# A change to a kernel

A Trainium2 kernel in raw Bass. Each change is traced through the code before it is run; then its result is given, and at the end why.

## The inputs

From the reference program:

~~~python
kernel_name = 'mk_gnn_preln_d1_gnn_r64_40eea1'
~~~

The reference program's inputs, by name, type and shape:

~~~text
x: float32 [100000, 128]
src: int32 [25000]
dst: int32 [25000]
edge_attr_64: float32 [25000, 64]
L0_gnn_msg_w1: float32 [192, 128]
L0_gnn_msg_b1: float32 [128]
L0_gnn_msg_w2: float32 [128, 128]
L0_gnn_msg_b2: float32 [128]
L0_gnn_upd_w1: float32 [256, 128]
L0_gnn_upd_b1: float32 [128]
L0_gnn_upd_w2: float32 [128, 128]
L0_gnn_upd_b2: float32 [128]
~~~

## The kernel

This version passes the check below. Parts that the changes do not touch are left out, as marked.

~~~python
import concourse.bass as bass
from concourse import mybir
from concourse.alu_op_type import AluOpType as ALU
from contextlib import ExitStack
def bass_preln_gnn(
    nc: bass.Bass,
    x: bass.AP,
    src: bass.AP,
    dst: bass.AP,
    edge_attr: bass.AP,
    msg_w1: bass.AP,
    msg_b1: bass.AP,
# ... lines 13 to 19 left out
):
    f32 = mybir.dt.float32
    bf16 = mybir.dt.bfloat16
    i32 = mybir.dt.int32
    ACT = mybir.ActivationFunctionType
    AX = mybir.AxisListType
    NODES, D = x.shape
    EDGES, DE = edge_attr.shape
    EPS = 1e-5
    P = 128
    T = 16
    GN = P * T
    C = 4
    GE = P * C
    Q = T // 4
    G = -(-NODES // GN)
    LAST = G - 1
    R = 4
    TV = 9
    AHEAD = 2
    assert 2 * DE == P and C == 4 and T == 16 and 8 < TV < 12
    assert G == -(-EDGES // GE) and LAST % R == 0
    NODE_LAST = NODES - GN
    EDGE_LAST = EDGES - GE
    CARRY_LAST = EDGE_LAST - 1 - (LAST - 1) * GE
# ... lines 45 to 50 stand in the diff
    SW = EDGES // SB
    FLAT = 4 * SW + (4 + SB) * GE + 2
    assert SW * SB == EDGES
    ctx = ExitStack()
    with ctx:
        def sb(name, shape, dt=f32):
            return ctx.enter_context(nc.sbuf_tensor(name, shape, dt))
        def ps(name):
            return ctx.enter_context(nc.psum_tensor(name, [P, 512], f32))
        def sem(name):
            return ctx.enter_context(nc.semaphore(name))
        mask_dram = nc.dram_tensor("mask_dram", [G, GE], bf16, kind="Internal").ap()
        src_sorted = nc.dram_tensor("src_sorted", [EDGES, 1], i32, kind="Internal").ap()
        dst_sorted = nc.dram_tensor("dst_sorted", [EDGES, 1], i32, kind="Internal").ap()
        erow_dram = nc.dram_tensor("erow_dram", [G * GE, D], f32, kind="Internal").ap()
        attr_sorted = nc.dram_tensor("attr_sorted", [EDGES, DE], f32, kind="Internal").ap()
        W1a = sb("W1a", [D, D])
# ... lines 68 to 77 stand in the diff
        ident = sb("ident", [P, P])
        ones = sb("ones", [P, P])
        pad = sb("pad", [1, 2])
        xin = [sb(f"xin{s}", [P, T, D]) for s in range(R)]
        y = [sb(f"y{s}", [P, T, D]) for s in range(2)]
        hT = [sb(f"hT{s}", [D, 512]) for s in range(2)]
        uT = [sb(f"uT{q}", [D, 4, P]) for q in range(Q)]
        xs = [sb(f"xs{s}", [P, C, D]) for s in range(R)]
        xd = [sb(f"xd{s}", [P, C, D]) for s in range(R)]
        ys = [sb(f"ys{s}", [P, C, D]) for s in range(2)]
# ... lines 88 to 90 left out
        run = [sb(f"run{s}", [D, GE]) for s in range(2)]
        hsT, hdT, eaT = sb("hsT", [D, GE]), sb("hdT", [D, GE]), sb("eaT", [P, 2 * P])
        zT, ueT = sb("zT", [D, GE]), sb("ueT", [D, C, P])
# ... lines 94 to 101 left out
        DEXT = FLAT - GE - 2
        dext = flat[0:G, DEXT:DEXT + GE + 2].bitcast(i32)
        d_prev, d_cur, d_next = dext[:, 0:GE], dext[:, 1:GE + 1], dext[:, 2:GE + 2]
        srow = ueT[0:G, :, :].rearrange("g c p -> g (c p)").bitcast(i32)
        gidx = sb("gidx", [G, 1], i32)
# ... lines 107 to 118 stand in the diff
        skip = sb("skip", [P, 1])
        flags = sb("flags", [1, 2], i32)
        bT = [ps("bT0"), ps("bT1")]
# ... lines 122 to 127 stand in the diff
        s_store = [sem(f"s_store{s}") for s in range(R)]
        s_keep = [sem(f"s_keep{s}") for s in range(R)]
        s_scat = [sem(f"s_scat{s}") for s in range(R)]
        s_late, s_back = sem("s_late"), sem("s_back")
        s_w, s_dext, s_srow, s_mstore = sem("s_w"), sem("s_dext"), sem("s_srow"), sem("s_mstore")
        s_fill, s_ident, s_iota = sem("s_fill"), sem("s_ident"), sem("s_iota")
        s_idc, s_bad = sem("s_idc"), sem("s_bad")
        s_sorted_keys = sem("s_sorted_keys")
        s_flag_ps, s_flag = sem("s_flag_ps"), sem("s_flag")
        s_mrow, s_idf, s_idx_ps, s_idx = sem("s_mrow"), sem("s_idf"), sem("s_idx_ps"), sem("s_idx")
        s_w2t_ps, s_w2t, s_v_ps, s_v = sem("s_w2t_ps"), sem("s_w2t"), sem("s_v_ps"), sem("s_v")
        s_ln = sem("s_ln")
        s_root = sem("s_root")
        s_tiles_stats = sem("s_tiles_stats")
        s_y = sem("s_y")
        s_ye = sem("s_ye")
        s_y2, s_y3 = sem("s_y2"), sem("s_y3")
        s_c2 = sem("s_c2")
        p_hT, p_ea, p_hs, p_hd = sem("p_hT"), sem("p_ea"), sem("p_hs"), sem("p_hd")
        p_pre, p_z, p_m, p_out, p_oute = (sem(n) for n in ("p_pre", "p_z", "p_m", "p_out", "p_oute"))
# ... lines 148 to 153 stand in the diff
        dst_blk = flat[0:G, 0:SW].bitcast(i32)
        pos_blk = flat[0:G, SW:2 * SW]
        cmp_a, cmp_b = flat[0:G, 2 * SW:3 * SW], flat[0:G, 3 * SW:4 * SW]
        base_f = 4 * SW
        own = flat[0:G, base_f:base_f + GE]
        own_b = flat[0:G, base_f + GE:base_f + 2 * GE]
# ... lines 160 to 165 stand in the diff
        def filled(i, k, slots):
            return (R // slots) * i + k // slots + 1
        def node_rows(t, base):
            return t[bass.ds(base, GN), :].rearrange("(p t) d -> p t d", t=T)
        def attr_rows(t, base):
            return t[bass.ds(base, GE), :].rearrange("(c p) d -> p c d", c=C)
        def col(v):
            return v.rearrange("(n a) -> n a", a=1)
        W_LOADS = 13 * 16
        block = ctx.enter_context(nc.Block())
        @block.sync
        def _(sp):
# ... lines 178 to 194 stand in the diff
                for b in range(SB):
                    if b:
                        sp.wait_ge(r_step, 4 * GE * b)
                    sp.dma_start(dst_blk, dst[b * SW:(b + 1) * SW].partition_broadcast(G)).then_inc(r_blk, 16)
                sp.wait_ge(r_rank, 1)
                def attr_column(c):
                    rest = edge_attr[0:LAST * GE, :].rearrange("(g n) d -> g n d", n=GE)[:, c, :]
                    sp.dma_start(attr_row[0:LAST, :], rest).then_inc(r_row, 16)
                    sp.dma_start(attr_row[LAST:G, :], edge_attr[bass.ds(c + EDGE_LAST, 1), :]).then_inc(r_row, 16)
                attr_column(0)
                with sp.Fori(1, GE) as c:
                    sp.wait_ge(r_scat, c * 48)
                    attr_column(c)
# ... lines 208 to 220 stand in the diff
            def load_edges(g, base, s):
                m = mask_dram[bass.ds(g, 1), :].rearrange("a n -> (a n)")
                sp.dma_start(mask[s][:, :], m.partition_broadcast(P)).then_inc(s_ea[s], 16)
                with sp.If(unsorted != 0):
                    sp.dma_start(ea[s][:, :, :], attr_rows(attr_sorted, base)).then_inc(s_ea[s], 16)
                with sp.If(unsorted == 0):
# ... lines 227 to 229 left out
            def keep_rows(g, s):
                sp.wait_ge(v_oute, g + 1)
                sp.dma_start(erow_dram[bass.ds(g * GE, GE), :].rearrange("(p c) d -> p c d", c=C),
                             xd[s][:, :, :]).then_inc(s_keep[s], 16)
# ... lines 234 to 262 left out
            for k in range(R):
                step(LAST // R - 1, k)
            last_step()
            for k in range(R):
                sp.wait_ge(s_keep[k], 16 * (LAST // R))
                sp.wait_ge(s_store[k], 16 * (LAST // R + Q * (k == 0)))
        @block.gpsimd
        def _(pool):
            def carry_wait(n=0):
                pool.tensor_tensor(out=pad[:, n:n + 1], in0=ident[0:1, 0:1], in1=ident[0:1, 0:1], op=ALU.add)
# ... lines 273 to 284 stand in the diff
                pool.iota(pos_blk, pattern=[[1, SW]], base=0, channel_multiplier=0,
                          allow_small_or_imprecise_dtypes=True).then_inc(r_iota, 1)
                pool.iota(own, pattern=[[1, GE]], base=0, channel_multiplier=0,
                          allow_small_or_imprecise_dtypes=True).then_inc(r_iota, 1)
                pool.wait_ge(r_rank, 1)
                pool.wait_ge(s_srow, 32)
                with pool.Fori(0, GE) as c:
                    pool.wait_ge(r_row, (c + 1) * 32)
                    pool.tensor_copy(rank_col, rank[:, bass.ds(c, 1)]).then_inc(r_col, 1)
                    pool.tensor_copy(src_col, srow[:, bass.ds(c, 1)]).then_inc(r_col, 1)
                    pool.tensor_copy(dst_col, dext[:, bass.ds(c + 1, 1)]).then_inc(r_col, 1)
                    pool.wait_ge(r_col, 3 * (c + 1))
                    carry_wait()
                    off = bass.IndirectOffsetOnAxis(rank_col, 0)
                    pool.indirect_dma_start(attr_sorted, off, attr_row, None).then_inc(r_scat, 16)
                    pool.indirect_dma_start(src_sorted, off, src_col, None).then_inc(r_scat, 16)
# ... lines 301 to 306 stand in the diff
                                            bass.IndirectOffsetOnAxis(in_idx[:, g, n, c:c + 1], 0)).then_inc(s_src[g % R], 16)
            def scatter(g, table):
# ... lines 309 to 319 stand in the diff
                    if old >= 0:
                        pool.wait_ge(s_ye, 2 * old + 1)
                    gather(0, xs[n % R], n)
                    if old >= 0:
# ... lines 324 to 329 stand in the diff
                    scatter(g - 1, row_idx)
            pool.wait_ge(v_oute, G)
            pool.wait_ge(s_store[LAST % R], 16 * (LAST // R + Q))
# ... lines 333 to 345 stand in the diff
                    pool.wait_ge(s_back, 16 * (g + 1))
                    pool.wait_ge(s_oi, g + 1)
                    carry_wait()
                    for c in range(C):
                        pool.indirect_dma_start(out, bass.IndirectOffsetOnAxis(o_idx[:, c:c + 1], 0), xd[0][:, c, :], None,
# ... lines 351 to 364 stand in the diff
                        last.then_inc(s_y3, 1)
            def norm_edges(s, r, js):
                for j in js:
                    t, tile, k = (xs[r], ys, j) if j < C else (xd[r], yd, j - C)
                    last = nc.scalar.activation(tile[s][:, k, :], t[:, k, :], ACT.Identity,
# ... lines 370 to 382 stand in the diff
                nc.scalar.activation(st_root[:, j], st_v[:, j], ACT.Sqrt).then_inc(s_root, 1)
            root(0, slice(0, T))
            act.wait_ge(s_w2t_ps, 1)
# ... lines 386 to 398 stand in the diff
            def evac_u(g, k):
                act.wait_ge(p_pre, Q * g + k + 1)
                nc.scalar.activation(uT[k][:, :, :].rearrange("d c p -> d (c p)"), bP[0][:, :], ACT.Relu,
                                     bias=c1[:, 0:1]).then_inc(a_u, 1)
            def group(i, k):
                g, s = R * i + k, k % 2
                more = not isinstance(g, int) or g < LAST
                act.wait_ge(p_hT, Q * g + 2)
                relu_scaled(hT[1][:, :], bT[1][:, :]).then_inc(a_hT, 1)
                act.wait_ge(p_ea, g + 1)
                nc.scalar.activation(eaT[:, :], bM[:, 0:2 * P], ACT.Copy).then_inc(a_ea, 1)
                act.wait_ge(p_hs, g + 1)
                relu_scaled(hsT[:, :], bT[0][:, :]).then_inc(a_hs, 1)
# ... lines 412 to 430 left out
                nc.scalar.activation(ueT[:, :, :].rearrange("d c p -> d (c p)"), run[s][:, :], ACT.Relu,
                                     bias=c1[:, 0:1]).then_inc(a_ue, 1)
                if more:
                    act.wait_ge(s_ln, LN * (g + 3))
                    norm_edges(1 - s, (k + 1) % R, range(0, C))
                evac_u(g, 3)
                if more:
                    norm_edges(1 - s, (k + 1) % R, range(C, NE))
                    act.wait_ge(p_hT, Q * g + 5)
                    relu_scaled(hT[0][:, :], bT[0][:, :]).then_inc(a_hT, 1)
                    norm_tiles(1 - s, (k + 1) % R, range(TV, T - 4))
            for g in range(G):
# ... lines 443 to 531 stand in the diff
                V_.tensor_tensor(out=st_dif[:, j], in0=st[:, j, 1], in1=st[:, j, 4], op=ALU.subtract).then_inc(s_ln, 1)
                V_.scalar_tensor_tensor(out=st_q[:, j], in0=st[:, j, 2], scalar=float(D) * EPS, in1=st[:, j, 5],
                                        op0=ALU.add, op1=ALU.add).then_inc(s_ln, 1)
                V_.tensor_tensor(out=st_sum[:, j], in0=st[:, j, 1], in1=st[:, j, 4], op=ALU.add).then_inc(s_ln, 1)
                dve.wait_ge(s_ln, n + 1)
                V_.tensor_tensor(out=st_dd[:, j], in0=st_dif[:, j], in1=st_dif[:, j], op=ALU.mult).then_inc(s_ln, 1)
                dve.wait_ge(s_ln, n + 3)
                V_.tensor_scalar(mean[s][:, j], st_sum[:, j], 0.5, None, ALU.mult).then_inc(s_ln, 1)
                dve.wait_ge(s_ln, n + 4)
                V_.scalar_tensor_tensor(out=st_v[:, j], in0=st_dd[:, j], scalar=float(D) / 4, in1=st_q[:, j],
                                        op0=ALU.mult, op1=ALU.add).then_inc(s_ln, 1)
# ... lines 543 to 568 left out
            def norm(g, r, q, start=None):
                s = r % 2
                start = 4 * q if start is None else start
                for k in range(start, min(4 * q + 4, TV)):
                    last = norm_tile(s, r, k)
                last.then_inc(s_y, 1)
            dense_tiles = slice(0, T)
            dve.wait_ge(s_x[0], 16)
            stats(0, range(T)).then_inc(s_tiles_stats, 1)
            ln_variance(0, 0, dense_tiles)
            ln_inverse(0, dense_tiles)
            ln_newton1(0, dense_tiles)
# ... lines 581 to 589 stand in the diff
            ln_variance(1, 0, edge_tiles)
            ln_inverse(1, edge_tiles)
# ... lines 592 to 624 stand in the diff
                    dve.wait_ge((s_y2, s_y3)[q - 2], g + 1)
                o = xin[r][:, 4 * q:4 * q + 4, :].rearrange("p t d -> p (t d)")
                V_.tensor_tensor(out=o, in0=bO[q % 2][:, :], in1=o, op=ALU.add).then_inc(v_out, 1)
            def group(i, k):
                g, s = R * i + k, k % 2
                more = not isinstance(g, int) or g < LAST
                if more:
                    nxt = (k + 1) % R
                    dve.wait_ge(s_x[nxt], 16 * filled(i, k + 1, R))
                    dve.wait_ge(s_ln, LN * (g + 2))
                    stats(nxt, range(T)).then_inc(s_tiles_stats, 1)
                    dve.wait_ge(s_src[nxt], 2 * C * 16 * filled(i, k + 1, R))
                    stats(nxt, range(T, NT)).then_inc(s_tiles_stats, 1)
# ... lines 638 to 655 left out
                if more:
                    ln_rstd(g + 2, 1 - s)
                    wait(dve, p_hT, Q * g)
                    dve.wait_ge(s_ln, LN * (g + 3) - 2)
                    norm_tile(1 - s, (k + 1) % R, 0)
                    ln_starts(g + 2, 1 - s, g + 1)
                    norm_tile(1 - s, (k + 1) % R, 1)
# ... lines 663 to 668 stand in the diff
                add_out(g, k % R, 2)
                if not more:
                    add_out(g, k % R, 3)
                dve.wait_ge(p_oute, g + 1)
                o = xd[k % R][:, :, :]
# ... lines 674 to 701 stand in the diff
                return last
            def quarter(s, q):
                return [y[s][:, k, :] for k in range(4 * q, 4 * q + 4)]
            def update(g, k, h):
                pe.wait_ge(a_hT, Q * g + k + 1)
# ... lines 707 to 724 stand in the diff
                pe.wait_ge(s_y, (Q - 1) * g + 2)
                wait(pe, a_hT, Q * g)
                pe.wait_ge(s_ea[s], 32 * filled(i, k, 2))
                wait(pe, v_run, g)
                transposed(bT[1], quarter(s, 1)).then_inc(p_hT, 1)
                transposed(bM, [ea[s][:, c:c + 2, :].rearrange("p c d -> p (c d)") for c in range(0, C, 2)]).then_inc(p_ea, 1)
                wait(pe, a_u, Q * g)
                update(g, 0, hT[0])
                pe.wait_ge(s_ye, 2 * g + 1)
                pe.wait_ge(a_hT, Q * g + 1)
                transposed(bT[0], [ys[s][:, c, :] for c in range(C)]).then_inc(p_hs, 1)
                pe.wait_ge(s_y, (Q - 1) * g + 3)
# ... lines 737 to 740 left out
                wait(pe, a_z, g)
                for h in range(2):
                    mm(bP[1][:, :].rearrange("d (j h p) -> d j h p", j=2, h=2)[:, :, h, :], W1b[h][:, :],
                       eaT[:, :].rearrange("d (j p) -> d j p", j=2), start=h == 0, stop=False)
                pe.wait_ge(a_hs, g + 1)
                mm(bP[1][:, :], W1a[:, :], hsT[:, :], start=False, stop=True).then_inc(p_z, 1)
                pe.wait_ge(a_u, Q * g + 1)
                update(g, 1, hT[1])
                pe.wait_ge(s_ye, 2 * g + 2)
                transposed(bT[0], [yd[s][:, c, :] for c in range(C)]).then_inc(p_hd, 1)
                wait(pe, v_out, Q * g)
# ... lines 752 to 758 stand in the diff
                pe.wait_ge(a_hd, g + 1)
# ... lines 760 to 765 stand in the diff
                output(bO[1], uT[1]).then_inc(p_out, 1)
                pe.wait_ge(v_out, Q * g + 1)
                bias(bO[0], g)
                pe.wait_ge(a_u, Q * g + 3)
                update(g, 3, hT[1])
                output(bO[0], uT[2]).then_inc(p_out, 1)
                if more:
                    pe.wait_ge(s_y, (Q - 1) * g + 4)
# ... lines 774 to 779 stand in the diff
                if more:
                    update_edges()
                pe.wait_ge(v_out, Q * g + 2)
                bias(bO[1], g)
                pe.wait_ge(a_u, Q * g + 4)
                output(bO[1], uT[3]).then_inc(p_out, 1)
# ... lines 786 to 807 left out
~~~

## The check

Each version is built for the chip and then run in the instruction-level simulator with its race detector on. The run must end, and the outputs must be finite and agree with the reference within bounds. A version can fail by a data race, a semaphore race, a deadlock, NaN or inf, wrong values, a read of memory that it has not written, or a refusal by the build. The simulator fills memory that was never written with NaN and refuses most reads of bytes that still belong to an earlier tile.

## Change 1, to the kernel above

~~~diff
--- before.py
+++ after.py
@@ -45,6 +45,8 @@
     FAR = 1 << 20
     SQD = float(D) ** 0.5
     NT = T + 2 * C
+    NB = 65
+    FIRST = 2 * AHEAD * C
     LN = 12
     NE = 6
     SB = 10
@@ -68,10 +70,10 @@
         W1b = [sb(f"W1b{h}", [P, D]) for h in range(2)]
         W2, W2T, U1b, V = sb("W2", [D, D]), sb("W2T", [D, D]), sb("U1b", [D, D]), sb("V", [D, D])
         U1a, U2 = sb("U1a", [D, D]), sb("U2", [D, D])
-        b1, b2, c1 = sb("b1", [D, 1]), sb("b2", [D, 3]), sb("c1", [D, 1])
-        c2 = sb("c2", [3, 2 * D])
-        c2_hi, c2_mid, c2_lo = (sb(n, [3, 2 * D], bf16) for n in ("c2_hi", "c2_mid", "c2_lo"))
-        c2_rest, c2_rest2, c2_sum, c2_sum2 = (sb(n, [3, 2 * D]) for n in ("c2_rest", "c2_rest2", "c2_sum", "c2_sum2"))
+        b1, b2, c1 = sb("b1", [D, 1]), sb("b2", [D, NB]), sb("c1", [D, 1])
+        c2 = sb("c2", [P, 2 * D])
+        c2_hi, c2_mid, c2_lo = (sb(n, [NB, 2 * D], bf16) for n in ("c2_hi", "c2_mid", "c2_lo"))
+        c2_rest, c2_rest2 = (sb(n, [NB, 2 * D]) for n in ("c2_rest", "c2_rest2"))
         c2_parts = sb("c2_parts", [P, 4, D], bf16)
         vb_parts = sb("vb_parts", [P, D], bf16)
         ones_b = sb("ones_b", [P, GE], bf16)
@@ -107,12 +109,14 @@
         bound = sb("bound", [G, 1])
         lastg = sb("lastg", [G, 1])
         far_flag = sb("far_flag", [G, 1])
-        sf, df, wf = hsT[0:G, :], hdT[0:G, :], zT[0:G, :]
-        same_next, bad, first = (uT[n][0:G, :, :].rearrange("g c p -> g (c p)") for n in range(1, Q))
+        dkey = hdT[0:G, :]
+        raw = run[0][0:FIRST, 0:P].bitcast(i32)
+        rawf = run[0][0:FIRST, P:2 * P]
         bad_sum = sb("bad_sum", [G, 2])
         mrow = sb("mrow", [G, GE], bf16)
         in_idx, out_idx = sb("in_idx", [P, G, 2, C], i32), sb("out_idx", [P, G, C], i32)
         starts = sb("starts", [P, G, C])
+        first_idx = sb("first_idx", [P, 2, AHEAD, C], i32)
         row_idx = sb("row_idx", [P, G, C], i32)
         o_idx = sb("o_idx", [P, C], i32)
         rank_col, src_col, dst_col = (o_idx[0:G, n:n + 1] for n in range(3))
@@ -122,6 +126,7 @@
         bP = [ps("bP0"), ps("bP1")]
         bO = [ps("bO0"), ps("bO1")]
         bM, bE = ps("bM"), ps("bE")
+        late_ps = bE[:, C * G:C * G + 1]
         s_x = [sem(f"s_x{s}") for s in range(R)]
         s_ea = [sem(f"s_ea{s}") for s in range(2)]
         s_src = [sem(f"s_src{s}") for s in range(R)]
@@ -148,6 +153,8 @@
         a_hT, a_ea, a_hs, a_hd, a_u, a_z, a_ue = (sem(n) for n in ("a_hT", "a_ea", "a_hs", "a_hd", "a_u", "a_z", "a_ue"))
         v_run, v_out, v_oute = sem("v_run"), sem("v_out"), sem("v_oute")
         v_init = sem("v_init")
+        s_raw, s_rawf, s_first_ps, s_first = sem("s_raw"), sem("s_rawf"), sem("s_first_ps"), sem("s_first")
+        s_again, s_gathered, s_zero = sem("s_again"), sem("s_gathered"), sem("s_zero")
         r_blk, r_step, r_rank, r_row, r_scat, r_dma = (sem(n) for n in ("r_blk", "r_step", "r_rank", "r_row", "r_scat", "r_dma"))
         r_iota, r_col = sem("r_iota"), sem("r_col")
         s_skip, s_oi = sem("s_skip"), sem("s_oi")
@@ -160,6 +167,7 @@
         part = flat[0:G, base_f + 2 * GE:base_f + 2 * GE + SB * GE].rearrange("p (b c) -> p b c", b=SB)
         rank = flat[0:G, base_f + (2 + SB) * GE:base_f + (3 + SB) * GE].bitcast(i32)
         attr_row = cmp_a[:, 0:DE]
+        sf, df, wf, same_next, bad, first = (part[:, n, :] for n in range(6))
         def wait(eng, s, count):
             if not (isinstance(count, int) and count <= 0):
                 eng.wait_ge(s, count)
@@ -178,17 +186,21 @@
             def load_x(base, s):
                 sp.dma_start(xin[s][:, :, :], node_rows(x, base)).then_inc(s_x[s], 16)
             def load_keys(d):
-                mid = bass.AP(tensor=d.tensor, offset=d.offset + GE - 1, ap=[[GE, LAST - 1], [1, GE + 2]])
-                sp.dma_start(dext[1:LAST, :], mid).then_inc(s_dext, 16)
+                for a, b in ((1, 33), (33, LAST)):
+                    mid = bass.AP(tensor=d.tensor, offset=d.offset + a * GE - 1, ap=[[GE, b - a], [1, GE + 2]])
+                    sp.dma_start(dext[a:b, :], mid).then_inc(s_dext, 16)
                 sp.dma_start(dext[0:1, 1:GE + 2], d[0:GE + 1].rearrange("(a n) -> a n", a=1)).then_inc(s_dext, 16)
                 sp.dma_start(dext[LAST:G, 0:GE + 1], d[EDGE_LAST - 1:EDGES].rearrange("(a n) -> a n", a=1)).then_inc(s_dext, 16)
             def load_src(v):
                 sp.dma_start(srow[0:LAST, :], v[0:LAST * GE].rearrange("(g n) -> g n", n=GE)).then_inc(s_srow, 16)
                 sp.dma_start(srow[LAST:G, :], v[EDGE_LAST:EDGES].rearrange("(g n) -> g n", n=GE)).then_inc(s_srow, 16)
+            for n, d in enumerate((src, dst)):
+                sp.dma_start(raw[n * AHEAD * C:(n + 1) * AHEAD * C, :],
+                             d[0:AHEAD * GE].rearrange("(m p) -> m p", p=P)).then_inc(s_raw, 16)
             sp.wait_ge(s_fill, 2)
             load_keys(dst)
+            load_x(0, 0)
             load_src(src)
-            load_x(0, 0)
             sp.wait_ge(s_flag, 1)
             unsorted = sp.value_load(flags[0:1, 0:1])
             with sp.If(unsorted != 0):
@@ -208,13 +220,16 @@
                 sp.wait_ge(r_scat, GE * 48)
                 load_keys(dst_sorted.rearrange("n a -> (n a)"))
                 load_src(src_sorted.rearrange("n a -> (n a)"))
-                sp.wait_ge(s_dext, 96)
+                sp.wait_ge(s_dext, 128)
                 sp.wait_ge(s_srow, 64)
-            sp.wait_ge(s_dext, 48)
+            sp.wait_ge(s_dext, 64)
             sp.wait_ge(s_srow, 32)
             sp.sem_inc(s_sorted_keys, 1)
             load_x(GN, 1)
             load_x(2 * GN, 2)
+            with sp.If(unsorted != 0):
+                sp.wait_ge(s_again, AHEAD * 2 * C * 16)
+            sp.sem_inc(s_gathered, 1)
             sp.wait_ge(s_mrow, 1)
             sp.dma_start(mask_dram, mrow[:, :]).then_inc(s_mstore, 16)
             sp.wait_ge(s_mstore, 16)
@@ -273,12 +288,34 @@
             pool.memset(dext[:, 0:1], -1).then_inc(s_fill, 1)
             pool.memset(dext[:, GE + 1:GE + 2], FAR).then_inc(s_fill, 1)
             pool.iota(gidx[:, :], pattern=[[0, 1]], base=0, channel_multiplier=1).then_inc(s_iota, 1)
+            pool.memset(b2[:, :], 0.0).then_inc(s_zero, 1)
             pool.memset(ident[:, :], 0.0).then_inc(s_ident, 1)
             pool.memset(ones[:, :], 1.0).then_inc(s_ident, 1)
             pool.wait_ge(s_ident, 2)
             pool.affine_select(out=ident[:, :], in_=ident[:, :], compare_op=ALU.not_equal, fill=1.0,
                                base=0, pattern=[[-1, P]], channel_multiplier=1).then_inc(s_ident, 1)
             pool.wait_ge(s_ident, 3)
+            def first_gather(g):
+                for n, t in enumerate((xs[g], xd[g])):
+                    for c in range(C):
+                        pool.indirect_dma_start(t[:, c, :], None, x,
+                                                bass.IndirectOffsetOnAxis(first_idx[:, n, g, c:c + 1], 0)).then_inc(s_src[g], 16)
+            def split_biases():
+                pool.wait_ge(s_w, W_LOADS)
+                pool.wait_ge(s_v, 2)
+                pool.tensor_copy(c2_hi[:, :], c2[0:NB, :]).then_inc(s_c2, 1)
+                pool.wait_ge(s_c2, 1)
+                pool.tensor_tensor(out=c2_rest[:, :], in0=c2[0:NB, :], in1=c2_hi[:, :], op=ALU.subtract).then_inc(s_c2, 1)
+                pool.wait_ge(s_c2, 2)
+                pool.tensor_copy(c2_mid[:, :], c2_rest[:, :]).then_inc(s_c2, 1)
+                pool.wait_ge(s_c2, 3)
+                pool.tensor_tensor(out=c2_rest2[:, :], in0=c2_rest[:, :], in1=c2_mid[:, :], op=ALU.subtract).then_inc(s_c2, 1)
+                pool.wait_ge(s_c2, 4)
+                pool.tensor_copy(c2_lo[:, :], c2_rest2[:, :]).then_inc(s_c2, 1)
+            pool.wait_ge(s_first, 1)
+            first_gather(0)
+            split_biases()
+            first_gather(1)
             pool.wait_ge(s_flag, 1)
             unsorted = pool.value_load(flags[0:1, 0:1])
             with pool.If(unsorted != 0):
@@ -301,6 +338,13 @@
                     pool.indirect_dma_start(dst_sorted, off, dst_col, None).then_inc(r_scat, 16)
                     pool.wait_ge(r_scat, (c + 1) * 48)
                     carry_wait(1)
+                pool.wait_ge(s_idx, 3)
+                for g in range(AHEAD):
+                    pool.wait_ge(s_src[g], 2 * C * 16)
+                    for n, t in enumerate((xs[g], xd[g])):
+                        for c in range(C):
+                            pool.indirect_dma_start(t[:, c, :], None, x,
+                                                    bass.IndirectOffsetOnAxis(in_idx[:, g, n, c:c + 1], 0)).then_inc(s_again, 16)
             def gather(n, t, g):
                 for c in range(C):
                     pool.indirect_dma_start(t[:, c, :], None, x,
@@ -309,11 +353,7 @@
                 for c in range(C):
                     pool.indirect_dma_start(out, bass.IndirectOffsetOnAxis(table[:, g, c:c + 1], 0), xd[g % R][:, c, :], None,
                                             bounds_check=NODES - 1, oob_is_err=False).then_inc(s_scat[g % R], 16)
-            pool.wait_ge(s_idx, 2)
-            for g in range(AHEAD):
-                gather(0, xs[g % R], g)
-                gather(1, xd[g % R], g)
-            pool.wait_ge(s_idx, 5)
+            pool.wait_ge(s_idx, 3)
             for g in range(G):
                 n, old = g + AHEAD, g + AHEAD - R
                 if n < G:
@@ -324,6 +364,10 @@
                         pool.wait_ge(s_scat[n % R], 16 * C * (old // R + 1))
                         pool.wait_ge(s_keep[n % R], 16 * (old // R + 1))
                     gather(1, xd[n % R], n)
+                if g == 1:
+                    pool.wait_ge(s_idx, 5)
+                    pool.wait_ge(s_flag, 2)
+                    late = pool.value_load(flags[0:1, 1:2])
                 if g > 0:
                     pool.wait_ge(v_oute, g)
                     pool.wait_ge(s_store[(g - 1) % R], 16 * ((g - 1) // R + 1))
@@ -333,13 +377,10 @@
             for k in range(R):
                 pool.wait_ge(s_scat[k], 16 * C * (LAST // R))
             scatter(LAST, out_idx)
-            for k in range(R):
-                pool.wait_ge(s_scat[k], 16 * C * (LAST // R + (k == 0)))
-            pool.wait_ge(s_flag, 2)
-            late = pool.value_load(flags[0:1, 1:2])
             with pool.If(late != 0):
                 for k in range(R):
                     pool.wait_ge(s_keep[k], 16 * (LAST // R))
+                    pool.wait_ge(s_scat[k], 16 * C * (LAST // R + (k == 0)))
                 with pool.Fori(0, LAST) as g:
                     pool.tensor_copy(o_idx[:, :], out_idx[:, g, :]).then_inc(s_oi, 1)
                     pool.dma_start(xd[0][:, :, :], erow_dram[bass.ds(g * GE, GE), :].rearrange("(p c) d -> p c d", c=C)).then_inc(s_back, 16)
@@ -351,14 +392,18 @@
                                                 bounds_check=NODES - 1, oob_is_err=False).then_inc(s_late, 16)
                     pool.wait_ge(s_late, 16 * C * (g + 1))
                     carry_wait(1)
+            for k in range(R):
+                pool.wait_ge(s_scat[k], 16 * C * (LAST // R + (k == 0)))
         @block.scalar
         def _(act):
             def relu_scaled(o, i):
                 return nc.scalar.activation(o, i, ACT.Relu, scale=SQD)
-            def norm_tiles(s, r, js):
+            def norm_tiles(s, r, js, first=False):
                 for j in js:
                     last = nc.scalar.activation(y[s][:, j, :], xin[r][:, j, :], ACT.Identity,
                                                 scale=rstd[s][:, j:j + 1], bias=shift[s][:, j:j + 1])
+                    if first and j in (3, 7, TV - 1):
+                        last.then_inc(s_y, 1)
                     if j == 3 * T // 4 - 1:
                         last.then_inc(s_y2, 1)
                     if j == T - 1:
@@ -370,13 +415,12 @@
                                                 scale=rstd[s][:, T + j:T + j + 1], bias=shift[s][:, T + j:T + j + 1])
                     if k == C - 1:
                         last.then_inc(s_ye, 1)
-            act.wait_ge(s_dext, 48)
-            act.wait_ge(v_init, 4)
-            for t, v in ((W2[:, :], msg_w2), (U1b[:, :], upd_w1[D:2 * D, :]), (b2[:, 0:1], col(msg_b2)), (b2[:, 1:2], col(msg_b2)),
-                         (b2[:, 2:3], col(msg_b2)), (b1[:, :], col(msg_b1)), (c1[:, :], col(upd_b1)),
+            act.wait_ge(s_zero, 1)
+            act.wait_ge(v_init, 2)
+            for t, v in ((W2[:, :], msg_w2), (U1b[:, :], upd_w1[D:2 * D, :]), (b2[:, 0:1], col(msg_b2)), (b2[:, 32:33], col(msg_b2)),
+                         (b2[:, 64:65], col(msg_b2)), (U1a[:, :], upd_w1[0:D, :]), (c1[:, :], col(upd_b1)),
                          (W1a[:, :], msg_w1[0:D, :]), (W1b[0][0:DE, :], msg_w1[D:D + DE, :]), (W1b[1][DE:P, :], msg_w1[D:D + DE, :]),
-                         (U1a[:, :], upd_w1[0:D, :]), (U2[:, :], upd_w2),
-                         (c2[:, 0:D], upd_b2.partition_broadcast(3))):
+                         (b1[:, :], col(msg_b1)), (U2[:, :], upd_w2), (c2[:, 0:D], upd_b2.partition_broadcast(P))):
                 act.dma_start(t, v).then_inc(s_w, 16)
             def root(chain, j=slice(0, NT)):
                 act.wait_ge(s_ln, LN * chain + 6)
@@ -386,13 +430,20 @@
             nc.scalar.activation(W2T[:, :], bM[:, 0:D], ACT.Copy).then_inc(s_w2t, 1)
             act.wait_ge(s_v_ps, 1)
             nc.scalar.activation(V[:, :], bE[:, 0:D], ACT.Copy).then_inc(s_v, 1)
-            nc.scalar.activation(c2[:, D:2 * D], bE[0:3, D:2 * D], ACT.Copy).then_inc(s_v, 1)
+            nc.scalar.activation(c2[0:NB, D:2 * D], bE[0:NB, D:2 * D], ACT.Copy).then_inc(s_v, 1)
             act.wait_ge(s_v, 2)
             act.wait_ge(s_w, W_LOADS)
+            act.wait_ge(s_ln, LN)
+            norm_tiles(0, 0, range(0, T // 2), True)
             act.wait_ge(p_hT, 1)
             relu_scaled(hT[0][:, :], bT[0][:, :]).then_inc(a_hT, 1)
-            act.wait_ge(s_ln, LN)
-            norm_tiles(0, 0, range(TV, T - 4))
+            norm_tiles(0, 0, range(T // 2, T - 4), True)
+            act.wait_ge(v_init, 5)
+            act.wait_ge(s_c2, 5)
+            for row, t in ((0, c2_hi), (32, c2_mid), (64, c2_lo)):
+                nc.scalar.activation(vb_parts[row:row + 1, :], t[row:row + 1, D:2 * D], ACT.Copy).then_inc(s_c2, 1)
+                nc.scalar.activation(c2_parts[row:row + 1, :, :], t[row:row + 1, 0:D].rearrange("p (a d) -> p a d", a=1)
+                                     .to_broadcast([1, 4, D]), ACT.Copy).then_inc(s_c2, 1)
             root(1, slice(T, NT))
             act.wait_ge(s_ln, 2 * LN)
             norm_edges(0, 0, range(NE))
@@ -443,89 +494,29 @@
                 group(g // R, g % R)
         @block.vector
         def _(dve):
-            nc.vector.memset(run[1][:, :], 0.0).then_inc(v_init, 1)
-            nc.vector.memset(ones_b[:, :], 1.0).then_inc(v_init, 1)
             for h in range(2):
                 nc.vector.memset(W1b[h][:, :], 0.0).then_inc(v_init, 1)
+            nc.vector.memset(ones_b[:, :], 1.0).then_inc(v_init, 1)
+            nc.vector.memset(vb_parts[:, :], 0.0).then_inc(v_init, 1)
+            dve.wait_ge(s_raw, 32)
+            nc.vector.tensor_copy(rawf, raw).then_inc(s_rawf, 1)
             nc.vector.memset(c2_parts[:, :, :], 0.0).then_inc(v_init, 1)
-            nc.vector.memset(vb_parts[:, :], 0.0).then_inc(v_init, 1)
+            dve.wait_ge(s_first_ps, 1)
+            nc.vector.tensor_copy(first_idx[:, :, :, :].rearrange("p n g c -> p (n g c)"), bT[1][:, 0:FIRST]).then_inc(s_first, 1)
+            nc.vector.memset(run[1][:, :], 0.0).then_inc(v_init, 1)
             def stats(r, js):
                 for j in js:
                     t, k = (xin[r], j) if j < T else (xs[r], j - T) if j < T + C else (xd[r], j - T - C)
                     last = nc.vector.bn_stats(st[:, j, :], t[:, k, :])
                 return last
-            dve.wait_ge(s_dext, 48)
+            dve.wait_ge(s_dext, 64)
             dve.wait_ge(s_fill, 2)
             nc.vector.tensor_tensor(out=bad, in0=d_cur, in1=d_next, op=ALU.is_gt).then_inc(s_idc, 1)
             dve.wait_ge(s_idc, 1)
             nc.vector.reduce_sum(bad_sum[:, 0:1], bad, axis=AX.X).then_inc(s_bad, 1)
             dve.wait_ge(s_flag_ps, 1)
             nc.vector.tensor_copy(flags[0:1, 0:1], bE[0:1, 0:1]).then_inc(s_flag, 1)
-            dve.wait_ge(s_flag, 1)
-            unsorted = dve.value_load(flags[0:1, 0:1])
-            with dve.If(unsorted != 0):
-                dve.wait_ge(r_iota, 2)
-                dve.wait_ge(s_iota, 1)
-                nc.vector.tensor_copy(df[:, :], d_cur).then_inc(r_dma, 1)
-                nc.vector.tensor_scalar(bound[:, :], gidx[:, :], float(GE), float(EDGE_LAST), ALU.mult, ALU.min).then_inc(r_dma, 1)
-                dve.wait_ge(r_dma, 2)
-                nc.vector.tensor_scalar(own, own, bound[:, 0:1], None, ALU.add).then_inc(r_dma, 1)
-                dve.wait_ge(r_dma, 3)
-                for b in range(SB):
-                    dve.wait_ge(r_blk, 16 * (b + 1))
-                    nc.vector.tensor_scalar(own_b, own, float(b * SW), None, ALU.subtract).then_inc(r_dma, 1)
-                    dve.wait_ge(r_dma, b + 4)
-                    def count_column(c):
-                        n = c * 4 + b * 4 * GE
-                        wait(dve, r_step, n)
-                        nc.vector.tensor_scalar(cmp_a, dst_blk, df[:, bass.ds(c, 1)], 32768.0, ALU.subtract, ALU.mult).then_inc(r_step, 1)
-                        dve.wait_ge(r_step, n + 1)
-                        nc.vector.scalar_tensor_tensor(out=cmp_b, in0=cmp_a, scalar=own_b[:, bass.ds(c, 1)], in1=pos_blk,
-                                                       op0=ALU.subtract, op1=ALU.add).then_inc(r_step, 1)
-                        dve.wait_ge(r_step, n + 2)
-                        nc.vector.tensor_scalar(cmp_a, cmp_b, 0.0, None, ALU.is_lt).then_inc(r_step, 1)
-                        dve.wait_ge(r_step, n + 3)
-                        nc.vector.reduce_sum(part[:, b, bass.ds(c, 1)], cmp_a, axis=AX.X).then_inc(r_step, 1)
-                    count_column(0)
-                    with dve.Fori(1, GE) as c:
-                        count_column(c)
-                    dve.wait_ge(r_step, (b + 1) * 4 * GE)
-                nc.vector.reduce_sum(own_b, part.rearrange("p b c -> p c b"), axis=AX.X).then_inc(r_dma, 1)
-                dve.wait_ge(r_dma, SB + 4)
-                nc.vector.tensor_copy(rank, own_b).then_inc(r_rank, 1)
-            dve.wait_ge(s_sorted_keys, 1)
-            dve.wait_ge(s_iota, 1)
             V_ = nc.vector
-            V_.tensor_copy(sf[:, :], srow[:, :]).then_inc(s_idf, 1)
-            V_.tensor_copy(df[:, :], d_cur).then_inc(s_idf, 1)
-            V_.tensor_tensor(out=same_next, in0=d_cur, in1=d_next, op=ALU.is_equal).then_inc(s_idc, 1)
-            V_.tensor_tensor(out=mrow[:, :], in0=d_cur, in1=d_prev, op=ALU.is_equal).then_inc(s_mrow, 1)
-            def index_table(n, t, bank):
-                dve.wait_ge(s_idx_ps, n + 1)
-                V_.tensor_copy(t.rearrange("p g c -> p c g"),
-                               bank[:, 0:C * G].rearrange("p (c g) -> p c g", c=C)).then_inc(s_idx, 1)
-            index_table(0, in_idx[:, :, 0, :], bT[0])
-            index_table(1, in_idx[:, :, 1, :], bT[1])
-            V_.tensor_scalar(bound[:, :], gidx[:, :], float(GN), float(GN), ALU.mult, ALU.add).then_inc(s_idc, 1)
-            V_.tensor_scalar(lastg[:, :], gidx[:, :], float(LAST), float(FAR), ALU.is_equal, ALU.mult).then_inc(s_idc, 1)
-            dve.wait_ge(s_idc, 4)
-            V_.tensor_scalar(bound[:, :], bound[:, :], float(NODE_LAST), lastg[:, 0:1], ALU.min, ALU.add).then_inc(s_idc, 1)
-            dve.wait_ge(s_idf, 2)
-            V_.scalar_tensor_tensor(out=wf[:, :], in0=same_next, scalar=float(FAR), in1=df[:, :],
-                                    op0=ALU.mult, op1=ALU.add).then_inc(s_idf, 1)
-            V_.tensor_tensor(out=first, in0=d_cur, in1=d_prev, op=ALU.not_equal).then_inc(s_idf, 1)
-            dve.wait_ge(s_idc, 5)
-            V_.tensor_scalar(bad, df[:, :], bound[:, 0:1], None, ALU.is_ge).then_inc(s_idc, 1)
-            dve.wait_ge(s_idc, 6)
-            V_.reduce_sum(bad_sum[:, 1:2], bad, axis=AX.X).then_inc(s_bad, 1)
-            index_table(2, out_idx[:, :, :], bP[0])
-            index_table(3, starts[:, :, :], bP[1])
-            dve.wait_ge(s_flag_ps, 2)
-            V_.tensor_copy(flags[0:1, 1:2], bO[1][0:1, 0:1]).then_inc(s_flag, 1)
-            V_.tensor_scalar(skip[:, :], bO[1][:, 0:1], 1.0, float(FAR), ALU.min, ALU.mult).then_inc(s_skip, 1)
-            dve.wait_ge(s_skip, 1)
-            V_.tensor_scalar(row_idx[:, :, :].rearrange("p g c -> p c g"),
-                             bP[0][:, 0:C * G].rearrange("p (c g) -> p c g", c=C), skip[:, 0:1], None, ALU.add).then_inc(s_idx, 1)
             def ln_variance(chain, s, j=slice(0, NT)):
                 n = LN * chain
                 dve.wait_ge(s_tiles_stats, 1 if j.stop == T else 2 * chain)
@@ -581,9 +572,52 @@
             ln_newton2(0, dense_tiles)
             ln_rstd(0, 0, dense_tiles, 2)
             ln_shift(0, 0, dense_tiles)
-            dve.wait_ge(s_ln, LN - 1)
-            for q in range(Q - 1):
-                norm(0, 0, q)
+            dve.wait_ge(s_flag, 1)
+            unsorted = dve.value_load(flags[0:1, 0:1])
+            with dve.If(unsorted != 0):
+                dve.wait_ge(r_iota, 2)
+                dve.wait_ge(s_iota, 1)
+                nc.vector.tensor_copy(dkey, d_cur).then_inc(r_dma, 1)
+                nc.vector.tensor_scalar(bound[:, :], gidx[:, :], float(GE), float(EDGE_LAST), ALU.mult, ALU.min).then_inc(r_dma, 1)
+                dve.wait_ge(r_dma, 2)
+                nc.vector.tensor_scalar(own, own, bound[:, 0:1], None, ALU.add).then_inc(r_dma, 1)
+                dve.wait_ge(r_dma, 3)
+                for b in range(SB):
+                    dve.wait_ge(r_blk, 16 * (b + 1))
+                    nc.vector.tensor_scalar(own_b, own, float(b * SW), None, ALU.subtract).then_inc(r_dma, 1)
+                    dve.wait_ge(r_dma, b + 4)
+                    def count_column(c):
+                        n = c * 4 + b * 4 * GE
+                        wait(dve, r_step, n)
+                        nc.vector.tensor_scalar(cmp_a, dst_blk, dkey[:, bass.ds(c, 1)], 32768.0, ALU.subtract, ALU.mult).then_inc(r_step, 1)
+                        dve.wait_ge(r_step, n + 1)
+                        nc.vector.scalar_tensor_tensor(out=cmp_b, in0=cmp_a, scalar=own_b[:, bass.ds(c, 1)], in1=pos_blk,
+                                                       op0=ALU.subtract, op1=ALU.add).then_inc(r_step, 1)
+                        dve.wait_ge(r_step, n + 2)
+                        nc.vector.tensor_scalar(cmp_a, cmp_b, 0.0, None, ALU.is_lt).then_inc(r_step, 1)
+                        dve.wait_ge(r_step, n + 3)
+                        nc.vector.reduce_sum(part[:, b, bass.ds(c, 1)], cmp_a, axis=AX.X).then_inc(r_step, 1)
+                    count_column(0)
+                    with dve.Fori(1, GE) as c:
+                        count_column(c)
+                    dve.wait_ge(r_step, (b + 1) * 4 * GE)
+                nc.vector.reduce_sum(own_b, part.rearrange("p b c -> p c b"), axis=AX.X).then_inc(r_dma, 1)
+                dve.wait_ge(r_dma, SB + 4)
+                nc.vector.tensor_copy(rank, own_b).then_inc(r_rank, 1)
+            dve.wait_ge(s_sorted_keys, 1)
+            dve.wait_ge(s_iota, 1)
+            def index_table(n, t, bank):
+                dve.wait_ge(s_idx_ps, n + 1)
+                V_.tensor_copy(t.rearrange("p g c -> p c g"),
+                               bank[:, 0:C * G].rearrange("p (c g) -> p c g", c=C)).then_inc(s_idx, 1)
+            V_.tensor_tensor(out=first, in0=d_cur, in1=d_prev, op=ALU.not_equal).then_inc(s_idf, 1)
+            V_.tensor_copy(sf, srow[:, :]).then_inc(s_idf, 1)
+            V_.tensor_copy(df, d_cur).then_inc(s_idf, 1)
+            V_.tensor_tensor(out=mrow[:, :], in0=d_cur, in1=d_prev, op=ALU.is_equal).then_inc(s_mrow, 1)
+            index_table(0, starts[:, :, :], bM)
+            index_table(1, in_idx[:, :, 0, :], bO[0])
+            index_table(2, in_idx[:, :, 1, :], bO[1])
+            dve.wait_ge(s_gathered, 1)
             dve.wait_ge(s_src[0], 2 * C * 16)
             edge_tiles = slice(T, NT)
             stats(0, range(T, NT)).then_inc(s_tiles_stats, 1)
@@ -592,33 +626,29 @@
             ln_newton1(1, edge_tiles)
             ln_newton2(1, edge_tiles)
             ln_rstd(1, 0, edge_tiles)
-            dve.wait_ge(s_idx, 4)
+            dve.wait_ge(s_idx, 1)
             ln_starts(1, 0, 0)
             ln_shift(1, 0, edge_tiles)
-            dve.wait_ge(s_w, W_LOADS)
-            dve.wait_ge(s_v, 2)
-            dve.wait_ge(s_ident, 2)
-            V_.tensor_copy(c2_hi[:, :], c2[:, :]).then_inc(s_c2, 1)
-            dve.wait_ge(s_c2, 1)
-            V_.tensor_tensor(out=c2_rest[:, :], in0=c2[:, :], in1=c2_hi[:, :], op=ALU.subtract).then_inc(s_c2, 1)
-            dve.wait_ge(s_c2, 2)
-            V_.tensor_copy(c2_mid[:, :], c2_rest[:, :]).then_inc(s_c2, 1)
-            dve.wait_ge(s_c2, 3)
-            V_.tensor_tensor(out=c2_rest2[:, :], in0=c2_rest[:, :], in1=c2_mid[:, :], op=ALU.subtract).then_inc(s_c2, 1)
-            dve.wait_ge(s_c2, 4)
-            V_.tensor_copy(c2_lo[:, :], c2_rest2[:, :]).then_inc(s_c2, 1)
-            dve.wait_ge(s_ident, 3)
-            V_.tensor_scalar(c2_sum[:, :], c2_hi[:, :], ident[0:3, 0:1], None, ALU.mult).then_inc(s_c2, 1)
-            dve.wait_ge(s_c2, 6)
-            V_.scalar_tensor_tensor(out=c2_sum2[:, :], in0=c2_mid[:, :], scalar=ident[0:3, 1:2], in1=c2_sum[:, :],
-                                    op0=ALU.mult, op1=ALU.add).then_inc(s_c2, 1)
-            dve.wait_ge(s_c2, 7)
-            dve.wait_ge(v_init, 6)
-            for n in range(5):
-                t, half = (vb_parts[0:3, :], slice(D, 2 * D)) if n == 4 else (c2_parts[0:3, n, :], slice(0, D))
-                last = V_.scalar_tensor_tensor(out=t, in0=c2_lo[:, half], scalar=ident[0:3, 2:3],
-                                               in1=c2_sum2[:, half], op0=ALU.mult, op1=ALU.add)
-            last.then_inc(s_c2, 1)
+            V_.tensor_tensor(out=same_next, in0=d_cur, in1=d_next, op=ALU.is_equal).then_inc(s_idc, 1)
+            V_.tensor_scalar(bound[:, :], gidx[:, :], float(GN), float(GN), ALU.mult, ALU.add).then_inc(s_idc, 1)
+            V_.tensor_scalar(lastg[:, :], gidx[:, :], float(LAST), float(FAR), ALU.is_equal, ALU.mult).then_inc(s_idc, 1)
+            dve.wait_ge(s_idc, 4)
+            V_.tensor_scalar(bound[:, :], bound[:, :], float(NODE_LAST), lastg[:, 0:1], ALU.min, ALU.add).then_inc(s_idc, 1)
+            dve.wait_ge(s_idf, 3)
+            V_.scalar_tensor_tensor(out=wf, in0=same_next, scalar=float(FAR), in1=df,
+                                    op0=ALU.mult, op1=ALU.add).then_inc(s_idf, 1)
+            dve.wait_ge(s_idc, 5)
+            V_.tensor_scalar(bad, df, bound[:, 0:1], None, ALU.is_ge).then_inc(s_idc, 1)
+            dve.wait_ge(s_idc, 6)
+            V_.reduce_sum(bad_sum[:, 1:2], bad, axis=AX.X).then_inc(s_bad, 1)
+            def scatter_tables():
+                index_table(3, out_idx[:, :, :], bE)
+                dve.wait_ge(s_flag_ps, 2)
+                V_.tensor_copy(flags[0:1, 1:2], late_ps[0:1, :]).then_inc(s_flag, 1)
+                V_.tensor_scalar(skip[:, :], late_ps, 1.0, float(FAR), ALU.min, ALU.mult).then_inc(s_skip, 1)
+                dve.wait_ge(s_skip, 1)
+                V_.tensor_scalar(row_idx[:, :, :].rearrange("p g c -> p c g"),
+                                 bE[:, 0:C * G].rearrange("p (c g) -> p c g", c=C), skip[:, 0:1], None, ALU.add).then_inc(s_idx, 1)
             def add_out(g, r, q):
                 dve.wait_ge(p_out, Q * g + q + 1)
                 if q >= 2:
@@ -663,6 +693,8 @@
                     ln_shift(g + 2, 1 - s)
                     norm(g + 1, (k + 1) % R, 0, 2)
                 add_out(g, k % R, 1)
+                if g == 0:
+                    scatter_tables()
                 if more:
                     norm(g + 1, (k + 1) % R, 1)
                     norm(g + 1, (k + 1) % R, 2)
@@ -674,28 +706,28 @@
                 V_.tensor_tensor(out=o, in0=bE[:, :].rearrange("p (c d) -> p c d", c=C), in1=o, op=ALU.add).then_inc(v_oute, 1)
                 if more:
                     add_out(g, k % R, 3)
-            dve.wait_ge(v_init, 1)
+            dve.wait_ge(v_init, 6)
             for g in range(G):
                 group(g // R, g % R)
         @block.tensor
         def _(pe):
             mm = nc.tensor.matmul
             pe.wait_ge(s_ident, 3)
+            pe.wait_ge(s_rawf, 1)
+            nc.tensor.transpose(bT[1][:, 0:FIRST], rawf, ident[0:FIRST, 0:FIRST]).then_inc(s_first_ps, 1)
             pe.wait_ge(s_bad, 1)
             mm(bE[0:1, 0:1], bad_sum[:, 0:1], ones[0:G, 0:1], start=True, stop=True).then_inc(s_flag_ps, 1)
-            for n, (t, bank) in enumerate(((sf, bT[0]), (df, bT[1]), (wf, bP[0]), (first, bP[1]))):
-                pe.wait_ge(s_idf, n + 1)
-                for c in range(C):
-                    last = nc.tensor.transpose(bank[:, c * G:(c + 1) * G], t[:, c * P:(c + 1) * P], ident[0:G, 0:G])
-                last.then_inc(s_idx_ps, 1)
-            pe.wait_ge(s_bad, 2)
-            mm(bO[1][:, 0:1], ones[0:G, :], bad_sum[:, 1:2], start=True, stop=True).then_inc(s_flag_ps, 1)
             pe.wait_ge(s_w, W_LOADS)
             nc.tensor.transpose(bM[:, 0:D], W2[:, :], ident[:, :]).then_inc(s_w2t_ps, 1)
             pe.wait_ge(s_w2t, 1)
             pe.wait_ge(s_flag, 1)
             mm(bE[:, 0:D], W2T[:, :], U1b[:, :], start=True, stop=True)
-            mm(bE[0:3, D:2 * D], b2[:, :], U1b[:, :], start=True, stop=True).then_inc(s_v_ps, 1)
+            mm(bE[0:NB, D:2 * D], b2[:, :], U1b[:, :], start=True, stop=True).then_inc(s_v_ps, 1)
+            def index_columns(n, t, bank):
+                pe.wait_ge(s_idf, n + 1)
+                for c in range(C):
+                    last = nc.tensor.transpose(bank[:, c * G:(c + 1) * G], t[:, c * P:(c + 1) * P], ident[0:G, 0:G])
+                last.then_inc(s_idx_ps, 1)
             def transposed(bank, tiles):
                 for k, t in enumerate(tiles):
                     last = nc.tensor.transpose(bank[:, k * P:(k + 1) * P], t, ident[:, :])
@@ -707,18 +739,21 @@
                 mm(bP[0][:, :], U1a[:, :], h[:, :], start=True, stop=True).then_inc(p_pre, 1)
             def bias(bank, g):
                 if isinstance(g, int) and g == 0:
-                    pe.wait_ge(s_c2, 8)
-                    pe.wait_ge(v_init, 2)
+                    pe.wait_ge(s_c2, 11)
+                    pe.wait_ge(v_init, 3)
                 mm(bank[:, :], ones_b[:, 0:P], c2_parts[:, :, :].rearrange("n a d -> n (a d)"), start=True, stop=False)
             def output(bank, u):
                 for c in range(4):
                     last = mm(bank[:, c * D:(c + 1) * D], u[:, c, :], U2[:, :], start=False, stop=c == 3)
                 return last
-            pe.wait_ge(s_idx, 5)
             pe.wait_ge(s_y, 1)
             transposed(bT[0], quarter(0, 0)).then_inc(p_hT, 1)
+            index_columns(0, first, bM)
+            index_columns(1, sf, bO[0])
+            index_columns(2, df, bO[1])
+            pe.wait_ge(s_first, 1)
             pe.wait_ge(s_v, 2)
-            pe.wait_ge(s_flag, 2)
+            pe.wait_ge(s_idx, 3)
             def group(i, k):
                 g, s = R * i + k, k % 2
                 more = not isinstance(g, int) or g < LAST
@@ -752,7 +787,7 @@
                 bias(bO[0], g)
                 output(bO[0], uT[0]).then_inc(p_out, 1)
                 if isinstance(g, int) and g == 0:
-                    pe.wait_ge(s_c2, 8)
+                    pe.wait_ge(s_c2, 11)
                 mm(bM[:, :], vb_parts[:, :], ones_b[:, :], start=True, stop=False)
                 pe.wait_ge(a_z, g + 1)
                 mm(bM[:, :], V[:, :], zT[:, :], start=False, stop=False)
@@ -760,6 +795,10 @@
                 mm(bM[:, :], U1a[:, :], hdT[:, :], start=False, stop=True).then_inc(p_m, 1)
                 pe.wait_ge(a_u, Q * g + 2)
                 update(g, 2, hT[0])
+                if g == 0:
+                    index_columns(3, wf, bE)
+                    pe.wait_ge(s_bad, 2)
+                    mm(late_ps, ones[0:G, :], bad_sum[:, 1:2], start=True, stop=True).then_inc(s_flag_ps, 1)
                 pe.wait_ge(s_y3, g + 1)
                 transposed(bT[1], quarter(s, 3)).then_inc(p_hT, 1)
                 bias(bO[1], g)
@@ -774,6 +813,8 @@
                     transposed(bT[0], quarter(1 - s, 0)).then_inc(p_hT, 1)
                 def update_edges():
                     wait(pe, v_oute, g)
+                    if g == 0:
+                        pe.wait_ge(s_idx, 5)
                     bias(bE, g)
                     pe.wait_ge(a_ue, g + 1)
                     output(bE, ueT).then_inc(p_oute, 1)
~~~

### Trace

1. The diff, in order.
 - Constants `NB = 65`, `FIRST = 16`. `b2` becomes [D,65], `c2` [P,2D], the splits have 65 rows, and `c2_sum*` go.
 - Scratch `sf, df, wf, same_next, bad, first` moves into `part`. `dkey` is in `hdT`, `raw/rawf` in `run[0]`. `first_idx` is new, and `late_ps` is a column of `bE`.
 - Seven new semaphores.
 - SP: raw keys loaded first, `load_keys` split in two (s_dext 64/128), `s_gathered` added.
 - Pool: `b2` memset, `first_gather`, `split_biases`, `s_again` regather, earlier `late` load, final `s_scat` waits moved.
 - ACT: first 12 node tiles normed here with `s_y`, and six bias row copies.
 - DVE: new memset order, tables reordered, `scatter_tables` inside group 0.
 - PE: raw transpose into `bT[1]`, tables into `bM, bO[0], bO[1], bE`, new waits.

2. Space. The `c2_sum*` removal frees 2 KiB per partition. `b2` grows by 248 bytes and `first_idx` adds 64. The total shrinks.

3. Scratch overlap. `part` starts at 4·SW+2·GE and holds 10·GE. `rank` follows, then `dext` at 4·SW+13·GE. Slots 0..5 miss both. Could the early `bad` (slot 4) still be in use when `count_column` writes `part`? DVE waits on `s_flag_ps`, which follows `s_bad` through PE. After counting, `part` is read into `own_b` and `r_dma` SB+4 is waited. Ordered.

4. Raw indices. Row n·8+(4g+c), column p of `raw` holds key g·512+128c+p. The transpose puts it at [p, n·8+4g+c], which is `first_idx[p,n,g,c]`. `in_idx` takes `t[:, c*P:(c+1)*P]` at row g, the same edge. Writers: the two DMAs reach `s_raw` 32, DVE writes `rawf` (columns 128..255, disjoint), PE waits `s_rawf`, DVE waits `s_first_ps`, Pool waits `s_first`. The next PE write to `bT[1]` is in group 0, behind `pe.wait_ge(s_first, 1)`. The later use of `run[0]` follows DVE's `s_first_ps` wait.

5. Key loads. Rows 1..32 and 33..LAST-1, then row 0 and row LAST: four DMAs, 64, doubled to 128 when unsorted. DVE waits 64; SP waits 128 in the branch. Counts agree.

6. Regather for unsorted input. Can DVE read `xs[0]` while Pool overwrites it? Pool waits `s_src[g]` 128, issues 8 DMAs per g, total 16·16 = 256. SP waits `AHEAD * 2 * C * 16` = 256 and increments `s_gathered`; DVE waits on that before edge stats. Pool needs `s_idx` 3, which DVE supplies before its `s_gathered` wait, so no cycle. `s_src` counts stay 128 per first filling.

7. Weights. The list has 13 loads, equal to `W_LOADS`. `b2` columns 0, 32, 64 are loaded after `s_zero`; the rest are 0. `bE[0:65, D:2D]` gives the bias at rows 0, 32, 64. `c2[0:65]` is fully written by the DMA and the ACT copy, and Pool waits for both. ACT takes hi from row 0, mid from 32, lo from 64: legal quadrant starts. The ones matmul sums all three with zeros elsewhere. Count: 5 Pool plus 6 ACT = 11, what PE waits for. `v_init` 5 covers `c2_parts` and `vb_parts`; 3 covers `ones_b`; 2 covers both `W1b`; 6 covers `run[1]`.

8. Pool arithmetic. The Trainium skill's GPSIMD page warns that consecutive Pool instructions are no barrier between cores. Each split step waits `s_c2` for the prior one, so the chain is ordered.

9. `s_y` has two incrementing engines. ACT gives 1 at tile 3, 2 at tile 7, 3 at tile 8. DVE's first increment is in `norm(1, ...)`. Could it stand in for ACT's third? Chain 1 on DVE needs `root(1)`, which ACT issues after tile 8 on a queue that the PSUM page calls strict FIFO; DVE reaches group 0 after that chain. PE waits of 1, 2, 3 are met by ACT alone, and 4 by DVE's first.

10. ACT startup. ACT waits `s_ln` 12, covering rstd and shift, then norms tiles 0..7, waits `p_hT` 1, then tiles 8..11. PE's `p_hT` 1 needs only `s_y` 1. Is there a cycle with Pool? ACT later waits `s_c2` 5; Pool needs `s_v` 2, incremented earlier on ACT. None. `add_out` overwriting `xin[0]` follows PE work that waited on `s_y`, or `s_y2/s_y3` directly.

11. Tables before group 0. Order `first`, `sf`, `df` matches `s_idf` 1, 2, 3 and tables 0, 1, 2. PE writes `bM` after `s_w2t`, and leaves `bM`, `bO` alone until `s_idx` 3. `ln_starts(1,0,0)` reads `starts`, covered by `s_idx` 1.

12. Bound tables. `s_idc`: bad 1, same_next 2, bound 3, lastg 4, bound 5, bad 6. `wf` follows the waits for `s_idc` 4 and `s_idf` 3, so both inputs are complete. It gives `s_idf` 4; the sum gives `s_bad` 2.

13. `bE` in group 0. PE transposes `wf` (`s_idx_ps` 4), then writes `late_ps` in the same bank. Does DVE's read of table 3 collide with that matmul? `scatter_tables` follows `add_out(..., 1)`, which waits `p_out` 2; that output is issued after the late matmul, and matmuls complete in program order by the TensorE page. No collision. `late_ps` is column C·G, past the table, and the transposed data is not accumulated upon afterwards. Then `update_edges` waits `s_idx` 5, the last DVE read of `bE`; the flag and skip reads precede it in FIFO, skip being waited explicitly.

14. Deadlock around it. PE needs `s_idf` 4 and `s_bad` 2, issued by DVE before group 0. DVE's `s_idx` 5 needs nothing later than `p_out` 2. PE's `s_y` 4 comes from the norm issued before `add_out(..., 1)`. Pool at g = 1 waits `s_idx` 5 and `s_flag` 2; group 0 needs only slots 0 and 1 gathered. No cycle.

15. Pool tail. In the late branch all `s_keep` and `s_scat` counts are waited before `xd[0]` is reloaded. Otherwise the final loop waits. `late` is loaded after `s_flag` 2.

16. `if g == 0` needs an integer g. DVE's loop is a Python `range`; PE's driver line is left out, a small doubt. Aliases in the left-out declarations also cannot be seen.

17. Weighing: no fault is met in the printed lines. The riskiest new access is the shared bank `bE` in group 0, closed by `dve.wait_ge(p_out, Q * g + q + 1)` on one side and `pe.wait_ge(s_idx, 5)` on the other. A pass is forecast.

Verdict before the run: it passes the check (chance of passing: 83 in 100).

### Result

The version passed the check.

## Why change 1 passed

A near version failed with a data race:

~~~text
RaceCondition: Serialization hazard (Pool instruction with Q7 core 2 reading SBUF partitions 32-47 then Pool instruction with Q7 core 0 reading SBUF partitions 32-47): the earlier instruction completes at semaphore $106 >= 128 and engine Pool has only waited for $106 >= 0 when the current instruction issues; two Q7 cores both reading, or both writing, the same 16 SBUF partitions at the same time can corrupt data and hang the Pool engine (seen on trn2 hardware). Make the Pool engine wait for the earlier instruction's completion before it issues the current one.
Earlier instruction:
[cut]
~~~

From that version to this one:

~~~diff
--- before.py
+++ after.py
@@ -304,5 +304,4 @@
                 pool.wait_ge(s_w, W_LOADS)
                 pool.wait_ge(s_v, 2)
-                pool.wait_ge(v_init, 6)
                 pool.tensor_copy(c2_hi[:, :], c2[0:NB, :]).then_inc(s_c2, 1)
                 pool.wait_ge(s_c2, 1)
@@ -314,9 +313,4 @@
                 pool.wait_ge(s_c2, 4)
                 pool.tensor_copy(c2_lo[:, :], c2_rest2[:, :]).then_inc(s_c2, 1)
-                pool.wait_ge(s_c2, 5)
-                for row, t in ((0, c2_hi), (32, c2_mid), (64, c2_lo)):
-                    pool.tensor_copy(vb_parts[row:row + 1, :], t[row:row + 1, D:2 * D]).then_inc(s_c2, 1)
-                    pool.tensor_copy(c2_parts[row:row + 1, :, :], t[row:row + 1, 0:D].rearrange("p (a d) -> p a d", a=1)
-                                     .to_broadcast([1, 4, D])).then_inc(s_c2, 1)
             pool.wait_ge(s_first, 1)
             first_gather(0)
@@ -445,4 +439,10 @@
             relu_scaled(hT[0][:, :], bT[0][:, :]).then_inc(a_hT, 1)
             norm_tiles(0, 0, range(T // 2, T - 4), True)
+            act.wait_ge(v_init, 5)
+            act.wait_ge(s_c2, 5)
+            for row, t in ((0, c2_hi), (32, c2_mid), (64, c2_lo)):
+                nc.scalar.activation(vb_parts[row:row + 1, :], t[row:row + 1, D:2 * D], ACT.Copy).then_inc(s_c2, 1)
+                nc.scalar.activation(c2_parts[row:row + 1, :, :], t[row:row + 1, 0:D].rearrange("p (a d) -> p a d", a=1)
+                                     .to_broadcast([1, 4, D]), ACT.Copy).then_inc(s_c2, 1)
             root(1, slice(T, NT))
             act.wait_ge(s_ln, 2 * LN)
~~~

The easiest place to break was the placement of the split bias rows at partitions 0, 32 and 64, behind `first_gather(0)`. In the near version Pool did it with `pool.tensor_copy(vb_parts[row:row + 1, :], ...)` and its `c2_parts` twin. By the message and the settled core rule, a Pool compute operand starting at partition 32 is read by core 0. The earlier Pool instruction had core 2 on partitions 32-47.

The message is cut. Its count of 128 equals the eight increments of 16 on `s_src[0]` in `first_gather(0)`, so the earlier instruction is likely its last indirect DMA. Pool had waited for 0 of that semaphore; the `s_c2` waits order only the split steps.

In this version the six copies are `nc.scalar.activation(...)` on ACT, behind `act.wait_ge(s_c2, 5)` and `act.wait_ge(v_init, 5)`. The five Pool operations left in `split_biases` use `c2[0:NB, :]` and whole tiles, all starting at partition 0, so core 2 keeps partitions 32-47. The kernel before the change did the bias work on DVE, on three rows starting at 0. The deciding rule comes from the message. No chip run is shown.

The trace in hindsight. The forecast was right. Steps 7 and 8 came nearest: step 7 put the six copies on ACT with the count 5 + 6 = 11, and step 8 ordered the Pool split chain. Neither compared operand start partitions with the gathers still in flight, and step 17 named `bE` as the riskiest access, so the trace never checked the risk that the near version met.

Step 10 is false in "needs only `s_y` 1": PE first passes `s_ident`, `s_rawf`, `s_bad`, `s_w`, `s_w2t` and `s_flag`. This is harmless, since ACT's earlier wait on `s_v_ps` shows PE already past them.

Step 11's read by `ln_starts`, step 4's later use of `run[0]` and step 16's PE driver rest on left-out lines. The pass settles step 16's doubts for the simulator.

To carry over. When partition-offset copies are put on Pool behind indirect DMAs that have not been waited for, count the Q7 cores from each operand's start partition and check that no two cores reach the same 16 partitions without a completion wait between them.
